# A change to a kernel

A Trainium2 kernel in raw Bass. Each change is traced through the code before it is run; then its result is given, and at the end why.

## The inputs

The reference program's inputs, by name, type and shape:

~~~text
x: float32 [8, 512, 512]
ctx_1024: float32 [8, 77, 512]
L0_ffn_w1: float32 [2048, 512]
L0_ffn_b1: float32 [2048]
L0_ffn_w2: float32 [512, 2048]
L0_ffn_b2: float32 [512]
~~~

## The kernel

This version passes the check below. Parts that the changes do not touch are left out, as marked.

~~~python
import concourse.bass as bass
from concourse import mybir
from concourse.alu_op_type import AluOpType as ALU
from contextlib import ExitStack
ACT = mybir.ActivationFunctionType
AX = mybir.AxisListType.X
F32 = mybir.dt.float32
BF16 = mybir.dt.bfloat16
P = 128
B, S, D = 8, 512, 512
T = 77
FF = 2048
Q = S // P
K = D // P
NF = FF // P
NT = B * Q
BIG = 1.0e30
EPS_LN = 1.0e-5
EPS_Q = 1.0e-8
MAGIC = 12582912.0
TWO23 = 8388608.0
C = P // B
CW = S // C + 1
SK = T + C - 1
RW = CW + 1
LAST = S - 1 - (C - 1) * CW
PAD = C * CW
DIAG = 40.0
OUT = 128.0
def constants(np):
    p = np.arange(P)
    c = RW - np.arange(RW, dtype=np.float32)
    step = np.eye(P) + np.where((p[:, None] // C == p[None, :] // C) & (p[:, None] == p[None, :] + 1), 1 / OUT, 0)
    first = np.where(p % C == 0, 0, BIG)
    begin = np.where(p % C == C - 1, RW - 1 - LAST, 0)
    return {
        "identity": np.eye(P, dtype=np.float32),
        "walk_step": step.astype(np.float32),
        "codes": np.broadcast_to(np.concatenate([c, c + DIAG]), (P, 2 * RW)).astype(np.float32).copy(),
        "ends": np.stack([first, begin], 1).astype(np.float32),
    }
WB = 8
RECIP_BITS = float(0x7EF311C3)
I32 = mybir.dt.int32
def build(nc, x, ctx_in, w1, b1, w2, b2, identity, walk_step, codes_in, ends_in, out):
    with ExitStack() as stack:
        def sb(name, shape, dt=F32):
            return stack.enter_context(nc.sbuf_tensor(name, shape, dt))
        def sem(name):
            return stack.enter_context(nc.semaphore(name))
# ... lines 51 to 54 left out
        ctx_rows = sb("ctx_rows", [P, B, D])
        ybuf = sb("ybuf", [P, 4, 512])
        ident = sb("ident", [P, P])
        identb = sb("identb", [P, P], BF16)
        walk = sb("walk", [P, P], BF16)
        codes = sb("codes", [P, 2 * RW])
        ends = sb("ends", [P, 2])
        stats = sb("stats", [P, 2, Q, 6])
        mv = sb("mv", [P, 2, Q, 2])
        small = sb("small", [P, 2, 7, Q])
        aa = sb("aa", [P, B])
        tiny = sb("tiny", [P, 1])
        magic = sb("magic", [P, 1])
        walked = sb("walked", [P, SK], BF16)
        wcodes = sb("wcodes", [P, 4, SK], BF16)
        span = sb("span", [P, 2, P])
        rmax = sb("rmax", [P, 2, Q])
        part = sb("part", [P, 8])
        ymax = sb("ymax", [P, NT + 4])
        wsc = sb("wsc", [P, 3, 20])
        bcol = sb("bcol", [P, NF + K])
        aff = sb("aff", [P, 6, NF])
        qrow = sb("qrow", [1, 8])
        qsc = sb("qsc", [P, 2, 2])
        onesr = sb("onesr", [1, P])
        hmax = sb("hmax", [P, B * 4 + 3])
        x2_dram = nc.dram_tensor("x2_dram", (B, P, Q, D), F32, kind="Internal").ap()
        h_dram = nc.dram_tensor("h_dram", (4, P, NF * S), F32, kind="Internal").ap()
        cost_dram = nc.dram_tensor("cost_dram", (B, C * (SK + 1) * CW), F32, kind="Internal").ap()
        s2_dram = nc.dram_tensor("s2_dram", (K, P), F32, kind="Internal").ap()
        b2_dram = nc.dram_tensor("b2_dram", (K, P), F32, kind="Internal").ap()
        half = 2 * NF * S
        X = big[:, 0:half].rearrange("p (b q d) -> p b q d", b=B, q=Q)
        Y2T = big[:, half:2 * half].rearrange("p (b k s) -> p b k s", b=B, k=K)
        H = big[:, :].rearrange("p (n f s) -> p n f s", n=4, f=NF)
        o = half
        R = big[:, o:o + (SK + 2) * RW]
        o += (SK + 2) * RW
        M = big[:, o:o + SK * RW]
        o += SK * RW
        COST = big[:, o:o + SK * CW]
        o += SK * CW
        L = big[:, o:o + SK * RW]
        o += SK * RW
        F = big[:, o:o + SK * RW]
        o += SK * RW
        assert o <= 2 * half
        ctxT = F[:, 0:K * B * T].rearrange("p (k n) -> p k n", k=K)
        dist = [z[:, 0:4 * PAD].rearrange("p (n s) -> p n s", n=4) for z in (R, M)]
        bbw = R[:, 4 * PAD:4 * PAD + 2 * Q * T].rearrange("p (n q i) -> p n q i", n=2, q=Q)
# ... lines 105 to 107 left out
        HI, MID, LO = [xq_store[0:T, 2048 * n:2048 * n + 2048].bitcast(BF16).rearrange("p (b d) -> p b d", b=B)
                       for n in range(3)]
        RAW = xq_store[:, :].rearrange("p (n s) -> p n s", n=NF)
        XQ = xq_store[:, :].bitcast(BF16).rearrange("p (b k s) -> p b k s", b=B, k=K)
        HQ = xq_store[:, :].bitcast(BF16).rearrange("p (n f s) -> p n f s", n=2, f=NF)
        Y = w1q_store[:, :].rearrange("p (n q d) -> p n q d", n=2, q=Q)
        YT = w2q_store[:, :].rearrange("p (n k s) -> p n k s", n=2, k=K)
        W1 = w1q_store[:, :].bitcast(BF16).rearrange("p (k f) -> p k f", k=K)
        W2 = w2q_store[:, :].bitcast(BF16).rearrange("p (f d) -> p f d", f=NF)
        XB = w1q_store[:, :].rearrange("p (n q d) -> p n q d", n=2, q=Q)
# ... lines 118 to 120 left out
        bank = [stack.enter_context(nc.psum_tensor(f"bank{n}", [P, 512], F32)) for n in range(8)]
# ... lines 122 to 126 left out
        s_aa = sem("s_aa")
        s_sq = sem("s_sq")
        s_e = sem("s_e")
# ... lines 130 to 137 left out
        s_tiny = sem("s_tiny")
        s_wmax = sem("s_wmax")
        s_ctp = sem("s_ctp")
        s_ctc = sem("s_ctc")
        s_var = sem("s_var")
        s_sd = sem("s_sd")
        s_y = sem("s_y")
        s_ytp = sem("s_ytp")
        s_ytc = sem("s_ytc")
        s_bb = sem("s_bb")
        s_d = sem("s_d")
        s_d2 = sem("s_d2")
        s_s0 = sem("s_s0")
        s_rc = sem("s_rc")
        s_c = sem("s_c")
        s_v = sem("s_v")
        s_wt = sem("s_wt")
        s_wq = sem("s_wq")
        s_wtp = sem("s_wtp")
        s_wtc = sem("s_wtc")
        s_dp = sem("s_dp")
        s_look = sem("s_look")
# ... lines 160 to 192 left out
        s_xbb = sem("s_xbb")
        s_l2 = sem("s_l2")
        s_o = sem("s_o")
        s_sum = sem("s_sum")
        s_out = [sem(f"s_out{n}") for n in range(2)]
        s_s2w = sem("s_s2w")
        s_s2r = sem("s_s2r")
        s_b1 = sem("s_b1")
        s_rows = sem("s_rows")
# ... lines 202 to 210 left out
        def _(sp):
            sp.dma_start(X[:, 0, :, :], x_v[0]).then_inc(s_x[0], 16)
            for dst, src in ((ident[:, :], identity), (ybuf[:, 0, 0:P], walk_step), (codes[:, :], codes_in),
                             (ends[:, :], ends_in)):
                sp.dma_start(dst, src).then_inc(s_const, 16)
            sp.dma_start(ctx_rows[0:T, :, :], ctx_in.rearrange("b i d -> i b d")).then_inc(s_ctx, 16)
            for b in range(1, 3):
                sp.dma_start(X[:, b, :, :], x_v[b]).then_inc(s_x[b], 16)
# ... lines 219 to 223 left out
            with nc.allow_non_contiguous_dma(reason="2048 words, off the critical path"):
                sp.dma_start(bcol[:, 0:NF], b1.rearrange("(n p) -> p n", p=P)).then_inc(s_b1, 16)
                sp.dma_start(bcol[:, NF:NF + K], b2.rearrange("(n p) -> p n", p=P)).then_inc(s_b1, 16)
            sp.wait_ge(s_zero, 1)
            for b in range(B):
                sp.dma_start(cost_dram[b, 0:C * SK * CW].rearrange("(c t) -> c t", c=C),
                             COST[C * b:C * b + C, :]).then_inc(s_gz, 16)
            sp.dma_start(cost_dram[:, C * SK * CW:].rearrange("b (o n) -> (b o) n", o=1),
                         COST[0:B, 0:C * CW]).then_inc(s_gz, 16)
            sp.wait_ge(s_gz, 16 * (B + 1))
            def read_costs(b):
                sp.wait_ge(s_gw[b % 2], 16 * (b // 2 + 1))
                sp.dma_start(COST[C * b:C * b + C, :],
                             cost_dram[b, 0:C * SK * CW].rearrange("(c t) -> c t", c=C)).then_inc(s_cost, 16)
            for b in range(B):
                sp.wait_ge(s_c, b + 1)
                skewed = cost_dram[b].rearrange("(c z) -> c z", c=C)[:, 0:T * CW]
                sp.dma_start(skewed.rearrange("c (i j) -> i c j", j=CW),
                             dist[b % 2][0:T, 3, :].rearrange("i (c j) -> i c j", j=CW)).then_inc(s_gw[b % 2], 16)
                if b >= 1:
                    read_costs(b - 1)
            read_costs(B - 1)
# ... lines 246 to 251 left out
            sp.wait_ge(s_lo, B)
            sp.dma_start(s2row, s2_dram.rearrange("n (o p) -> o (n p)", o=1).broadcast_to([P, D])).then_inc(s_s2r, 16)
            for n in range(4):
                for g in range(4):
# ... lines 256 to 258 left out
            for i in range(B):
# ... lines 260 to 262 left out
                if i >= 2:
                    sp.wait_ge(s_out[i % 2], 16 * (i // 2))
                sp.dma_start(XB[:, i % 2, :, :], x2_dram[order[i]]).then_inc(s_xb[i % 2], 16)
                if i == 0:
                    sp.wait_ge(s_rows, 1)
                    with nc.allow_non_contiguous_dma(reason="512 words"):
                        sp.dma_start(b2_dram.rearrange("n p -> p n"), aff[:, 1, 0:K]).then_inc(s_b2w, 16)
                    sp.wait_ge(s_b2w, 16)
                    sp.dma_start(b2row, b2_dram.rearrange("n (o p) -> o (n p)", o=1)
                                 .broadcast_to([P, D])).then_inc(s_b2r, 16)
                if i < 4:
                    for g in range(4):
# ... lines 275 to 277 left out
                        sp.dma_start(H[:, i, 4 * g:4 * g + 4, :],
                                     h_dram[i, :, g * 2048:g * 2048 + 2048]).then_inc(s_hre[i], 16)
                if i >= 1:
                    sp.wait_ge(s_sum, Q * i)
                    sp.dma_start(out_v[order[i - 1]], XB[:, (i - 1) % 2, :, :]).then_inc(s_out[(i - 1) % 2], 16)
            for q in range(Q):
                sp.wait_ge(s_sum, Q * (B - 1) + q + 1)
                sp.dma_start(out_v[order[B - 1]][:, q, :], XB[:, (B - 1) % 2, q, :]).then_inc(s_out[(B - 1) % 2], 16)
            sp.wait_ge(s_out[0], 16 * B // 2)
            sp.wait_ge(s_out[1], 16 * (B // 2 - 1 + Q))
        @block.gpsimd
        def _(pool):
            g = nc.gpsimd
            g.memset(COST, 0.0).then_inc(s_zero, 1)
            g.memset(tiny[:, :], 1e-30).then_inc(s_tiny, 1)
            g.memset(onesr[:, :], 1.0).then_inc(s_tiny, 1)
            g.memset(magic[:, :], MAGIC).then_inc(s_tiny, 1)
            for n in range(2):
                g.memset(dist[n][0:T, 3, S:PAD], BIG).then_inc(s_tiny, 1)
            pool.wait_ge(s_const, 64)
            g.tensor_copy(identb[:, :], ident[:, :]).then_inc(s_tiny, 1)
            g.tensor_copy(walk[:, :], ybuf[:, 0, 0:P]).then_inc(s_tiny, 1)
            pool.wait_ge(s_tiny, 7)
            for b in range(B):
                t = dist[b % 2][0:T]
                pool.wait_ge(s_sq, b + 1)
                g.tensor_tensor(t[:, 2, 0:S], t[:, 0, 0:S], t[:, 2, 0:S], ALU.subtract).then_inc(s_v, 1)
                pool.wait_ge(s_v, b + 1)
                pool.wait_ge(s_rc, b + 1)
                g.tensor_tensor(t[:, 2, 0:S], t[:, 2, 0:S], t[:, 3, 0:S], ALU.mult).then_inc(s_e, 1)
            for n in range(2 * NF):
                pool.wait_ge(s_wt, n + 1)
                if n >= 8:
                    pool.wait_ge(s_wtp, n - 7)
                g.tensor_scalar(wqb[:, n % 8, :], RAW[:, n % NF, :], -MAGIC, 1.0, ALU.add,
                                ALU.mult).then_inc(s_wq, 1)
                if n in (NF + 3, NF + 7):
                    for b in range(n - NF - 3, n - NF + 1):
                        pool.wait_ge(s_hi, b + 1)
                        g.tensor_tensor(ctx_rows[0:T, b, :], ctx_rows[0:T, b, :], HI[:, b, :],
                                        ALU.subtract).then_inc(s_r1, 1)
                if n in (NF + 11, NF + 15):
                    pool.wait_ge(s_wq, NF + 12)
                    for b in range(n - NF - 11, n - NF - 7):
                        pool.wait_ge(s_mid, b + 1)
                        g.tensor_tensor(LO[:, b, :], ctx_rows[0:T, b, :], MID[:, b, :], ALU.subtract).then_inc(s_lo, 1)
            for b in range(B):
                pool.wait_ge(s_ab, b + 1)
                if b >= 2:
                    pool.wait_ge(s_ex, Q * (b - 1))
                g.tensor_tensor(path[b % 2], spans[0], spans[1], ALU.mult).then_inc(s_path, 1)
            pool.wait_ge(s_qs, 1)
            for b in range(1, B, 2):
                pool.wait_ge(s_y2c, (b + 1) * K)
                for k in range(K):
                    ins = g.tensor_scalar(Y2T[:, b, k, :], Y2T[:, b, k, :], qsc[:, 0, 1:2], MAGIC, ALU.mult, ALU.add)
                ins.then_inc(s_xg, 1)
            pool.wait_ge(s_b2r, 16)
            for i in range(B):
                pool.wait_ge(s_xb[i % 2], 16 * (i // 2 + 1))
                for q in range(Q):
                    g.tensor_tensor(XB[:, i % 2, q, :], XB[:, i % 2, q, :], b2row, ALU.add).then_inc(s_xbb, 1)
                for q in range(Q):
                    n = i * Q + q
                    pool.wait_ge(s_xbb, n + 1)
                    pool.wait_ge(s_o, n + 1)
                    g.tensor_tensor(XB[:, i % 2, q, :], XB[:, i % 2, q, :], ybuf[:, q, :], ALU.add).then_inc(s_sum, 1)
        @block.scalar
        def _(act):
            a = nc.scalar
            ID = ACT.Identity
            for n in range(2 * K):
                act.wait_ge(s_ctp, n + 1)
                k, h = n // 2, n % 2
                a.activation(ctxT[:, k, 4 * T * h:4 * T * h + 4 * T], bank[n % 4][:, 0:4 * T], ID).then_inc(s_ctc, 1)
            def root(n, wait):
                act.wait_ge(s_var, wait)
                a.activation(small[:, n % 2, 1, :], small[:, n % 2, 0, :], ACT.Sqrt).then_inc(s_sd, 1)
            def costs(b):
                t = dist[b % 2][0:T]
                act.wait_ge(s_d, b + 1)
                if b >= 2:
                    act.wait_ge(s_c, b - 1)
                a.activation(t[:, 0, 0:S], bank[4 + b % 2][0:T, :], ACT.Relu, bias=aa[0:T, b:b + 1],
                             scale=-2.0).then_inc(s_d2, 1)
                act.wait_ge(s_d2, b + 1)
                a.activation(t[:, 1, 0:S], t[:, 0, 0:S], ACT.Sqrt, bias=tiny[0:T, :]).then_inc(s_s0, 1)
                act.wait_ge(s_s0, b + 1)
                a.activation(t[:, 2, 0:S], t[:, 1, 0:S], ACT.Square).then_inc(s_sq, 1)
            act.wait_ge(s_tiny, 7)
            root(0, 1)
            for b in range(B):
                if b >= 2:
                    act.wait_ge(s_aa, b - 1)
                a.activation(ybuf[0:T, 1 + b % 2, :], ctx_rows[0:T, b, :], ACT.Square,
                             accum_out=aa[0:T, b:b + 1]).then_inc(s_aa, 1)
            act.wait_ge(s_aa, B)
            root(1, 2)
            for b in range(B):
                if b >= 2:
                    act.wait_ge(s_d, b - 1)
                for k in range(K):
                    act.wait_ge(s_ytp, b * K + k + 1)
                    a.activation(YT[:, b % 2, k, :], bank[k][:, :], ID).then_inc(s_ytc, 1)
                if b >= 1:
                    costs(b - 1)
                if b + 2 < B:
                    root(b, b + 3)
            costs(B - 1)
            def weights(n):
                if n >= NF and n % 4 == 0:
                    act.wait_ge(s_wmax, 2 + (n - NF) // 4)
                col = n if n < NF else NF + (n - NF) // 4
                a.activation(RAW[:, n % NF, :], RAW[:, n % NF, :], ID, bias=magic[:, :],
                             scale=wsc[:, 2, col:col + 1]).then_inc(s_wt, 1)
            def turned(m):
                act.wait_ge(s_wtp, m + 1)
                src = bank[m % 4][:, 0:256].bitcast(BF16).rearrange("p (k f) -> p k f", k=4)
                if m < NF:
                    dst = W1[:, :, m * P:m * P + P]
                else:
                    dt_, h = (m - NF) // 4, (m - NF) % 4
                    dst = W2[:, 4 * h:4 * h + 4, dt_ * P:dt_ * P + P]
                a.activation(dst, src, ID).then_inc(s_wtc, 1)
            act.wait_ge(s_wmax, 1)
            for n in range(NF + 2):
# ... lines 404 to 407 left out
            for t in range(5):
# ... lines 409 to 411 left out
                if t == 0:
                    act.wait_ge(s_wq, NF + 4)
                    for b in range(B):
                        a.activation(HI[:, b, :], ctx_rows[0:T, b, :], ID).then_inc(s_hi, 1)
                else:
                    for n in range(NF + 4 * t - 4, NF + 4 * t):
                        turned(n)
                if t == 1:
                    act.wait_ge(s_wq, NF + 8)
                    for b in range(B):
                        act.wait_ge(s_r1, b + 1)
                        a.activation(MID[:, b, :], ctx_rows[0:T, b, :], ID).then_inc(s_mid, 1)
            with nc.allow_non_contiguous_dma(reason="512 words, off the critical path"):
                act.dma_start(s2_dram.rearrange("n p -> p n"), wsc[:, 1, NF:NF + 4]).then_inc(s_s2w, 16)
            def tokens_up(b):
                a.activation(Y2T[:, b, :, :], Y2T[:, b, :, :], ID, bias=magic[:, :],
                             scale=qsc[:, 0, 1:2]).then_inc(s_xt, 1)
# ... lines 429 to 462 left out
            for i in range(B):
                for g in range(4):
                    if i >= 4:
                        act.wait_ge(s_hre[i - 4], 64)
                    for f, m in [(f, 1) for f in range(4)] if i + g == 0 else [(4 * g, 4)]:
                        a.activation(H[:, i % 4, f:f + m, :], H[:, i % 4, f:f + m, :], ID,
                                     bias=magic[:, :], scale=qsc[:, 1, 1:2]).then_inc(s_ht, 1)
        @block.vector
        def _(dve):
            v = nc.vector
            chain = [0]
            def link(ins):
                chain[0] += 1
                ins.then_inc(s_dve, 1)
                dve.wait_ge(s_dve, chain[0])
            smalls = [0]
            def small_done(ins):
                smalls[0] += 1
                ins.then_inc(s_small, 1)
            def after_small():
                dve.wait_ge(s_small, smalls[0])
            def one_bn(b, q, src, base):
                v.bn_stats(stats[:, b % 2, q, :], src).then_inc(s_stat, 1)
            def rsqrt_step(b, n):
                m = small[:, b % 2]
                after_small()
                if n == 0:
                    small_done(v.reciprocal(m[:, 2, :], m[:, 1, :]))
                elif n == 1:
                    small_done(v.tensor_tensor(m[:, 3, :], m[:, 2, :], m[:, 2, :], ALU.mult))
                elif n == 2:
                    small_done(v.tensor_tensor(m[:, 3, :], m[:, 3, :], m[:, 0, :], ALU.mult))
                elif n == 3:
                    small_done(v.tensor_scalar(m[:, 3, :], m[:, 3, :], -0.5, 1.5, ALU.mult, ALU.add))
                else:
                    small_done(v.tensor_tensor(m[:, 5, :], m[:, 2, :], m[:, 3, :], ALU.mult))
            def variance(b, n):
                dve.wait_ge(s_stat, n)
                for q in range(Q):
                    v.bn_aggr(mv[:, b % 2, q, :], stats[:, b % 2, q, :]).then_inc(s_small, 1)
                smalls[0] += Q
                after_small()
                v.tensor_scalar(small[:, b % 2, 0, :], mv[:, b % 2, :, 1], EPS_LN, None, ALU.add).then_inc(s_var, 1)
            def w1_max(n):
                if n % 8 == 0:
                    dve.wait_ge(s_raw[n // 8], 16)
                v.tensor_reduce(wsc[:, 0, n:n + 1], RAW[:, n, :], AX, ALU.max,
                                apply_absolute_value=True).then_inc(s_dve, 1)
                chain[0] += 1
            for b in range(B + 4):
                p = b - 1
                if b < B:
                    dve.wait_ge(s_x[b], 16)
                for q in range(Q):
                    if b < B:
                        v.bn_stats(stats[:, b % 2, q, :], X[:, b, q, :]).then_inc(s_stat, 1)
                    if 0 <= p < B:
                        if q == 0:
                            dve.wait_ge(s_sd, p + 1)
                        rsqrt_step(p, q)
                if 0 <= p < B:
                    rsqrt_step(p, 4)
                    m = small[:, p % 2]
                    after_small()
                    small_done(v.tensor_tensor(m[:, 4, :], m[:, 5, :], m[:, 5, :], ALU.mult))
                if b < B:
                    variance(b, Q * (b + 1))
                if 0 <= p < B:
                    if p >= 2:
                        dve.wait_ge(s_ytp, K * (p - 1))
                    for q in range(Q):
                        v.tensor_scalar(Y[:, p % 2, q, :], X[:, p, q, :], mv[:, p % 2, q, 0:1], m[:, 5, q:q + 1],
                                        ALU.subtract, ALU.mult).then_inc(s_y, 1)
                    after_small()
                    small_done(v.tensor_tensor(m[:, 4, :], m[:, 4, :], mv[:, p % 2, :, 1], ALU.mult))
                if b - 3 >= 0 and b - 3 < B:
                    n = b - 3
                    t = dist[n % 2][0:T]
                    dve.wait_ge(s_s0, n + 1)
                    if n >= 2:
                        dve.wait_ge(s_gw[n % 2], 16 * (n // 2))
                    v.tensor_scalar(t[:, 3, 0:S].bitcast(I32), t[:, 1, 0:S].bitcast(I32), -1.0, RECIP_BITS, ALU.mult,
                                    ALU.add).then_inc(s_rc, 1)
                if 3 <= b < 11:
                    w1_max(2 * (b - 3))
                if 0 <= p < B:
                    after_small()
                    if p >= 2:
                        dve.wait_ge(s_d, p - 1)
                    v.tensor_scalar(bbw[:, p % 2, :, :], m[:, 4, :].unsqueeze(2).broadcast_to([P, Q, T]), -0.5 * D,
                                    None, ALU.mult).then_inc(s_bb, 1)
                if 3 <= b < 11:
                    w1_max(2 * (b - 3) + 1)
                if b - 3 >= 0 and b - 3 < B:
                    dve.wait_ge(s_e, n + 1)
                    v.scalar_tensor_tensor(out=t[:, 3, 0:S], in0=t[:, 1, 0:S], scalar=2.0, in1=t[:, 2, 0:S],
                                           op0=ALU.mult, op1=ALU.add).then_inc(s_c, 1)
            dve.wait_ge(s_dve, chain[0])
            link(v.tensor_scalar(wsc[:, 1, 0:NF], wsc[:, 0, 0:NF], EPS_Q, 1.0 / 127.0, ALU.max, ALU.mult))
            v.reciprocal(wsc[:, 2, 0:NF], wsc[:, 1, 0:NF]).then_inc(s_wmax, 1)
            def row(t, a, n):
                return R[:, t * RW + a:t * RW + a + n]
            left = [C * (i // C) + (i % C - 1) % C for i in range(32)]
# ... lines 566 to 574 left out
            chain[0] += 2
            v.tensor_tensor(M[:, 0:CW], row(0, 1, CW), row(0, 0, CW), ALU.min).then_inc(s_dp, 1)
            dve.wait_ge(s_cost, 16 * B)
            for t in range(SK):
                dve.wait_ge(s_dp, 1 + 3 * t)
                v.tensor_tensor_scan(row(t + 1, 1, CW), M[:, t * CW:t * CW + CW], COST[:, t * CW:t * CW + CW],
                                     row(t + 1, 0, 1), ALU.min, ALU.add).then_inc(s_dp, 1)
                v.tensor_tensor(F3[:, t, 1:RW], row(t, 0, CW), row(t, 1, CW), ALU.is_le).then_inc(s_dve, 1)
                dve.wait_ge(s_dp, 2 + 3 * t)
                if t + 1 < SK:
                    v.tensor_tensor(M[:, (t + 1) * CW:(t + 2) * CW], row(t + 1, 1, CW), row(t + 1, 0, CW),
                                    ALU.min).then_inc(s_dp, 1)
                    v.stream_shuffle(row(t + 2, 0, 1), row(t + 1, CW, 1), left).then_inc(s_dp, 1)
                v.tensor_tensor(L3[:, t, 1:RW], row(t + 1, 0, CW), M[:, t * CW:t * CW + CW],
                                ALU.is_lt).then_inc(s_dve, 1)
# ... lines 590 to 592 left out
            def way_on(k, n):
# ... lines 594 to 597 left out
                if n == 0:
                    v.scalar_tensor_tensor(out=F3[:, a:e, 1:RW], in0=F3[:, a:e, 1:RW], scalar=DIAG + 1,
                                           in1=codes[:, 1:RW].unsqueeze(1).broadcast_to([P, e - a, CW]),
                                           op0=ALU.mult, op1=ALU.add).then_inc(s_way, 1)
                elif n == 1:
                    dve.wait_ge(s_way, 3 * k + 1)
# ... lines 604 to 635 left out
            for n in range(SK):
# ... lines 637 to 642 left out
                v.scalar_tensor_tensor(out=junk, in0=both, scalar=at,
                                       in1=N3[:, t, :].unsqueeze(1).broadcast_to([P, 2, RW]), op0=ALU.is_equal,
                                       op1=ALU.mult, accum_out=walked[:, t:t + 1]).then_inc(s_look, 1)
                if n % WB < 3:
                    way_on(n // WB + 1, n % WB)
# ... lines 648 to 653 left out
            link(v.tensor_tensor(wcodes[:, 2, :], wcodes[:, 0, :], wcodes[:, 1, :], ALU.add))
            link(v.tensor_scalar(wcodes[:, 1, :], walked[:, :], DIAG + 0.5, -DIAG - 1, ALU.is_ge, ALU.mult))
            v.tensor_tensor(wcodes[:, 3, :], walked[:, :], wcodes[:, 1, :], ALU.add).then_inc(s_dsk, 1)
            dve.wait_ge(s_dskp, 1)
            link(v.tensor_copy(span[0:T, :, :], bank[7][0:T, 0:2 * P].rearrange("p (n c) -> p n c", n=2)))
            def on_path(b):
                c3 = codes[0:T, 1:RW].unsqueeze(1).broadcast_to([T, C, CW])
                sp3 = span[0:T, :, :].rearrange("p n (c b) -> p n b c", b=B)
                if b >= 1:
                    dve.wait_ge(s_path, b)
                for n, op in ((0, ALU.is_ge), (1, ALU.is_le)):
                    ins = v.tensor_tensor(spans[n].rearrange("p (c j) -> p c j", c=C), c3,
                                          sp3[:, n, b, :].unsqueeze(2).broadcast_to([T, C, CW]), op)
                ins.then_inc(s_ab, 1)
            on_path(0)
            on_path(1)
            for b in range(B + 1):
# ... lines 671 to 674 left out
                for q in range(Q):
                    n = b * Q + q
                    if b < B:
                        dve.wait_ge(s_ex, n + 1)
                        v.tensor_tensor_reduce(X[:, b, q, :], bank[4 + n % 4][:, :], X[:, b, q, :], 1.0, -3.0e38,
                                               ALU.add, ALU.max, rmax[:, b % 2, q:q + 1]).then_inc(s_x2, 1)
                    if p >= 0:
                        if q == 0:
                            dve.wait_ge(s_sd, B + p + 1)
                        rsqrt_step(p, q)
                for q in range(Q):
# ... lines 686 to 703 left out
            def step_size(n, src):
                v.tensor_reduce(ymax[:, NT + n:NT + n + 1], src, AX, ALU.max).then_inc(s_mx, 1)
                dve.wait_ge(s_mxp, n + 1)
                link(v.tensor_reduce(qrow[:, 0:1], bank[7][0:1, 0:P], AX, ALU.max))
                link(v.tensor_scalar(qrow[:, 1:2], qrow[:, 0:1], EPS_Q, 1.0 / 255.0, ALU.max, ALU.mult))
                v.reciprocal(qrow[:, 2:3], qrow[:, 1:2]).then_inc(s_qr, 1)
                dve.wait_ge(s_qb, n + 1)
                v.tensor_copy(qsc[:, n, :], bank[6][:, 0:2]).then_inc(s_qs, 1)
                dve.wait_ge(s_qs, n + 1)
            def on_grid(dst, bias, scale, t, done):
                link(v.reciprocal(t[0], scale))
                link(v.tensor_tensor(t[0], bias, t[0], ALU.mult))
                link(v.scalar_tensor_tensor(out=t[1], in0=t[0], scalar=-1.0, in1=t[0], op0=ALU.mult, op1=ALU.max))
                link(v.tensor_scalar(t[2], t[1], TWO23, TWO23, ALU.add, ALU.subtract))
                link(v.tensor_tensor(t[3], t[1], t[2], ALU.subtract))
                link(v.scalar_tensor_tensor(out=t[3], in0=t[1], scalar=TWO23, in1=t[3], op0=ALU.is_ge, op1=ALU.mult))
                link(v.tensor_tensor(t[2], t[2], t[3], ALU.add))
                link(v.tensor_scalar(t[0], t[0], 0.0, 2.0, ALU.is_ge, ALU.mult))
                link(v.scalar_tensor_tensor(out=t[2], in0=t[0], scalar=-1.0, in1=t[2], op0=ALU.add, op1=ALU.mult))
                v.tensor_tensor(dst, t[2], scale, ALU.mult).then_inc(done, 1)
            step_size(0, ymax[:, 0:NT])
            def tokens_down(b):
                dve.wait_ge(s_xg if b % 2 else s_xt, b // 2 + 1)
                v.tensor_scalar(XQ[:, b, :, :], Y2T[:, b, :, :], MAGIC, 0.0, ALU.subtract, ALU.max).then_inc(s_xq, 1)
            dve.wait_ge(s_wtp, 2 * NF)
            tokens_down(0)
# ... lines 730 to 739 left out
            for f in range(NF - 4, NF):
                dve.wait_ge(s_h, (B - 1) * NF + f + 1)
                n = B * 4 - 1 + f - (NF - 4)
                v.tensor_reduce(hmax[:, n:n + 1], H[:, (B - 1) % 4, f, :], AX, ALU.max).then_inc(s_hm, 1)
            dve.wait_ge(s_hm, B * 4 + 3)
            step_size(1, hmax[:, :])
            link(v.tensor_scalar(aff[:, 0, 0:K], wsc[:, 1, NF:NF + K], qsc[:, 1, 0:1], None, ALU.mult))
            on_grid(aff[:, 1, 0:K], bcol[:, NF:NF + K], aff[:, 0, 0:K], [aff[:, 2 + i, 0:K] for i in range(4)], s_rows)
            dve.wait_ge(s_s2r, 16)
            def hidden(i):
                for g in range(4):
                    if i >= 2 and g == 0:
                        dve.wait_ge(s_l2, Q * (i - 1))
                    for f, m in [(f, 1) for f in range(4)] if i + g == 0 else [(4 * g, 4)]:
                        dve.wait_ge(s_ht, f + 1 if m == 1 else 4 * i + g + 4)
                        v.tensor_scalar(HQ[:, i % 2, f:f + m, :], H[:, i % 4, f:f + m, :], MAGIC, 255.0,
                                        ALU.subtract, ALU.min).then_inc(s_hq, 1)
            hidden(0)
            link(v.tensor_scalar(s2row, s2row, qsc[:, 1, 0:1], None, ALU.mult))
            for i in range(B):
                if i + 1 < B:
                    hidden(i + 1)
                for q in range(Q):
                    n = i * Q + q
                    dve.wait_ge(s_l2, n + 1)
                    if n >= 4:
                        dve.wait_ge(s_sum, n - 3)
                    v.tensor_tensor(ybuf[:, q, :], bank[n % 4][:, :], s2row, ALU.mult).then_inc(s_o, 1)
        @block.tensor
        def _(pe):
            t = nc.tensor
            pe.wait_ge(s_ctx, 16)
            pe.wait_ge(s_const, 64)
            for n in range(2 * K):
                k, h = n // 2, n % 2
                if n >= 4:
                    pe.wait_ge(s_ctc, n - 3)
                for j in range(4):
                    last = t.transpose(bank[n % 4][:, T * j:T * j + T],
                                       ctx_rows[0:T, 4 * h + j, k * P:k * P + P], ident[0:T, 0:T])
                last.then_inc(s_ctp, 1)
            def turn(b):
                for k in range(K):
                    if b == 0 and k == 0:
                        pe.wait_ge(s_ctc, 2 * K)
                    if b >= 1:
                        pe.wait_ge(s_ytc, (b - 1) * K + k + 1)
                    for q in range(Q):
                        if k == 0:
                            pe.wait_ge(s_y, b * Q + q + 1)
                        last = t.transpose(bank[k][:, q * P:q * P + P], Y[:, b % 2, q, k * P:k * P + P], ident[:, :])
                    last.then_inc(s_ytp, 1)
            def distances(b):
                d = bank[4 + b % 2][0:T, :]
                pe.wait_ge(s_ytc, (b + 1) * K)
                if b >= 2:
                    pe.wait_ge(s_d2, b - 1)
                pe.wait_ge(s_bb, b + 1)
                for k in range(K):
                    t.matmul(d, ctxT[:, k, b * T:b * T + T], YT[:, b % 2, k, :], start=(k == 0), stop=False)
                for q in range(Q):
                    last = t.matmul(d[:, q * P:q * P + P], bbw[:, b % 2, q, :], ident[:, :], start=False,
                                    stop=(q == Q - 1))
                last.then_inc(s_d, 1)
            for b in range(B):
                turn(b)
                if b >= 1:
                    distances(b - 1)
            distances(B - 1)
            def turn_weights(n, k):
                if k == 0:
                    pe.wait_ge(s_wq, n + 1)
                    if n == 0:
                        pe.wait_ge(s_ytc, B * K)
                    if n >= 4:
                        pe.wait_ge(s_wtc, n - 3)
                ins = t.transpose(bank[n % 4][:, 64 * k:64 * k + 64].bitcast(BF16), wqb[:, n % 8, k * P:k * P + P],
                                  identb[:, :])
                if k == 3:
                    ins.then_inc(s_wtp, 1)
# ... lines 820 to 822 left out
            for n in range(SK - 1):
                c = SK - 1 - n
                pe.wait_ge(s_look, n + 1)
                t.matmul(bank[6][:, c - 1:c], walk[:, :], walked[:, c:c + 1], start=True, stop=True).then_inc(s_step, 1)
                if n >= 31:
                    turn_weights(NF + (n - 31) // 4, (n - 31) % 4)
# ... lines 829 to 831 left out
            for n in range(2):
                for c in range(C):
                    last = t.matmul(bank[7][0:T, n * P + c * B:n * P + c * B + B], wcodes[:, 2 + n, c:c + T],
                                    identb[:, c:c + C * (B - 1) + 1:C], start=True, stop=True)
            last.then_inc(s_dskp, 1)
            def gather(b):
                pe.wait_ge(s_path, b + 1)
                pe.wait_ge(s_lo, b + 1)
                for q in range(Q):
# ... lines 841 to 845 left out
                    for part_, first in ((HI, True), (MID, False), (LO, False)):
                        last = t.matmul(bank[4 + n % 4][:, :], path[b % 2][:, q * P:q * P + P], part_[:, b, :],
                                        start=first, stop=(part_ is LO))
                    last.then_inc(s_ex, 1)
            def turn2(b):
                for k in range(K):
                    if b == 0 and k == 0:
                        pe.wait_ge(s_wtc, 2 * NF)
                    if b >= 1:
                        pe.wait_ge(s_y2c, (b - 1) * K + k + 1)
                    for q in range(Q):
                        if k == 0:
                            pe.wait_ge(s_y2, b * Q + q + 1)
                        last = t.transpose(bank[k][:, q * P:q * P + P], ybuf[:, q, k * P:k * P + P], ident[:, :])
                    last.then_inc(s_y2p, 1)
            def spread(n):
                pe.wait_ge(s_mx, n + 1)
                t.transpose(bank[7][0:1, 0:P], ymax[:, NT + n:NT + n + 1], ident[:, :]).then_inc(s_mxp, 1)
                pe.wait_ge(s_qr, n + 1)
                t.matmul(bank[6][:, 0:2], onesr[:, :], qrow[:, 1:3], start=True, stop=True).then_inc(s_qb, 1)
# ... lines 866 to 907 left out
_INS = ["x", "ctx_1024", "L0_ffn_w1", "L0_ffn_b1", "L0_ffn_w2", "L0_ffn_b2"]
def kernel(**inputs):
# ... lines 910 to 918 left out
    for name, a in arrays.items():
        args.append(nc.dram_tensor(name, a.shape, mybir.dt.from_np(a.dtype), kind="ExternalInput").ap())
    out = nc.dram_tensor("out_0", (B, S, D), F32, kind="ExternalOutput").ap()
# ... lines 922 to 925 left out
~~~

## The check

Each version is built for the chip and then run in the instruction-level simulator with its race detector on. The run must end, and the outputs must be finite and agree with the reference within bounds. A version can fail by a data race, a semaphore race, a deadlock, NaN or inf, wrong values, a read of memory that it has not written, or a refusal by the build. The simulator fills memory that was never written with NaN and refuses most reads of bytes that still belong to an earlier tile.

## Change 1, to the kernel above

~~~diff
--- before.py
+++ after.py
@@ -40,7 +40,7 @@
         "ends": np.stack([first, begin], 1).astype(np.float32),
     }
 WB = 8
-RECIP_BITS = float(0x7EF311C3)
+RECIP_BITS = float(0x7E7311C3)
 I32 = mybir.dt.int32
 def build(nc, x, ctx_in, w1, b1, w2, b2, identity, walk_step, codes_in, ends_in, out):
     with ExitStack() as stack:
@@ -67,7 +67,8 @@
         magic = sb("magic", [P, 1])
         walked = sb("walked", [P, SK], BF16)
         wcodes = sb("wcodes", [P, 4, SK], BF16)
-        span = sb("span", [P, 2, P])
+        span = sb("span", [P, 2, P], BF16)
+        codesb = sb("codesb", [P, RW], BF16)
         rmax = sb("rmax", [P, 2, Q])
         part = sb("part", [P, 8])
         ymax = sb("ymax", [P, NT + 4])
@@ -150,6 +151,8 @@
         s_s0 = sem("s_s0")
         s_rc = sem("s_rc")
         s_c = sem("s_c")
+        s_c_last = sem("s_c_last")
+        s_sum_last = sem("s_sum_last")
         s_v = sem("s_v")
         s_wt = sem("s_wt")
         s_wq = sem("s_wq")
@@ -236,7 +239,10 @@
                 sp.dma_start(COST[C * b:C * b + C, :],
                              cost_dram[b, 0:C * SK * CW].rearrange("(c t) -> c t", c=C)).then_inc(s_cost, 16)
             for b in range(B):
-                sp.wait_ge(s_c, b + 1)
+                if b < B - 1:
+                    sp.wait_ge(s_c, b + 1)
+                else:
+                    sp.wait_ge(s_c_last, 1)
                 skewed = cost_dram[b].rearrange("(c z) -> c z", c=C)[:, 0:T * CW]
                 sp.dma_start(skewed.rearrange("c (i j) -> i c j", j=CW),
                              dist[b % 2][0:T, 3, :].rearrange("i (c j) -> i c j", j=CW)).then_inc(s_gw[b % 2], 16)
@@ -281,7 +287,10 @@
                     sp.wait_ge(s_sum, Q * i)
                     sp.dma_start(out_v[order[i - 1]], XB[:, (i - 1) % 2, :, :]).then_inc(s_out[(i - 1) % 2], 16)
             for q in range(Q):
-                sp.wait_ge(s_sum, Q * (B - 1) + q + 1)
+                if q < Q - 1:
+                    sp.wait_ge(s_sum, Q * (B - 1) + q + 1)
+                else:
+                    sp.wait_ge(s_sum_last, 1)
                 sp.dma_start(out_v[order[B - 1]][:, q, :], XB[:, (B - 1) % 2, q, :]).then_inc(s_out[(B - 1) % 2], 16)
             sp.wait_ge(s_out[0], 16 * B // 2)
             sp.wait_ge(s_out[1], 16 * (B // 2 - 1 + Q))
@@ -297,14 +306,17 @@
             pool.wait_ge(s_const, 64)
             g.tensor_copy(identb[:, :], ident[:, :]).then_inc(s_tiny, 1)
             g.tensor_copy(walk[:, :], ybuf[:, 0, 0:P]).then_inc(s_tiny, 1)
-            pool.wait_ge(s_tiny, 7)
-            for b in range(B):
+            g.tensor_copy(codesb[:, :], codes[:, 0:RW]).then_inc(s_tiny, 1)
+            pool.wait_ge(s_tiny, 8)
+            for b in range(B - 1):
                 t = dist[b % 2][0:T]
                 pool.wait_ge(s_sq, b + 1)
                 g.tensor_tensor(t[:, 2, 0:S], t[:, 0, 0:S], t[:, 2, 0:S], ALU.subtract).then_inc(s_v, 1)
                 pool.wait_ge(s_v, b + 1)
                 pool.wait_ge(s_rc, b + 1)
                 g.tensor_tensor(t[:, 2, 0:S], t[:, 2, 0:S], t[:, 3, 0:S], ALU.mult).then_inc(s_e, 1)
+                pool.wait_ge(s_e, b + 1)
+                g.tensor_tensor(t[:, 3, 0:S], t[:, 1, 0:S], t[:, 2, 0:S], ALU.add).then_inc(s_c, 1)
             for n in range(2 * NF):
                 pool.wait_ge(s_wt, n + 1)
                 if n >= 8:
@@ -337,7 +349,7 @@
                 pool.wait_ge(s_xb[i % 2], 16 * (i // 2 + 1))
                 for q in range(Q):
                     g.tensor_tensor(XB[:, i % 2, q, :], XB[:, i % 2, q, :], b2row, ALU.add).then_inc(s_xbb, 1)
-                for q in range(Q):
+                for q in range(Q if i < B - 1 else Q - 1):
                     n = i * Q + q
                     pool.wait_ge(s_xbb, n + 1)
                     pool.wait_ge(s_o, n + 1)
@@ -346,15 +358,12 @@
         def _(act):
             a = nc.scalar
             ID = ACT.Identity
-            for n in range(2 * K):
-                act.wait_ge(s_ctp, n + 1)
-                k, h = n // 2, n % 2
-                a.activation(ctxT[:, k, 4 * T * h:4 * T * h + 4 * T], bank[n % 4][:, 0:4 * T], ID).then_inc(s_ctc, 1)
             def root(n, wait):
                 act.wait_ge(s_var, wait)
                 a.activation(small[:, n % 2, 1, :], small[:, n % 2, 0, :], ACT.Sqrt).then_inc(s_sd, 1)
             def costs(b):
                 t = dist[b % 2][0:T]
+                act.wait_ge(s_aa, b + 1)
                 act.wait_ge(s_d, b + 1)
                 if b >= 2:
                     act.wait_ge(s_c, b - 1)
@@ -364,14 +373,12 @@
                 a.activation(t[:, 1, 0:S], t[:, 0, 0:S], ACT.Sqrt, bias=tiny[0:T, :]).then_inc(s_s0, 1)
                 act.wait_ge(s_s0, b + 1)
                 a.activation(t[:, 2, 0:S], t[:, 1, 0:S], ACT.Square).then_inc(s_sq, 1)
-            act.wait_ge(s_tiny, 7)
             root(0, 1)
-            for b in range(B):
-                if b >= 2:
-                    act.wait_ge(s_aa, b - 1)
-                a.activation(ybuf[0:T, 1 + b % 2, :], ctx_rows[0:T, b, :], ACT.Square,
-                             accum_out=aa[0:T, b:b + 1]).then_inc(s_aa, 1)
-            act.wait_ge(s_aa, B)
+            for n in range(2 * K):
+                act.wait_ge(s_ctp, n + 1)
+                k, h = n // 2, n % 2
+                a.activation(ctxT[:, k, 4 * T * h:4 * T * h + 4 * T], bank[n % 4][:, 0:4 * T], ID).then_inc(s_ctc, 1)
+            act.wait_ge(s_tiny, 8)
             root(1, 2)
             for b in range(B):
                 if b >= 2:
@@ -379,6 +386,10 @@
                 for k in range(K):
                     act.wait_ge(s_ytp, b * K + k + 1)
                     a.activation(YT[:, b % 2, k, :], bank[k][:, :], ID).then_inc(s_ytc, 1)
+                if b >= 2:
+                    act.wait_ge(s_aa, b - 1)
+                a.activation(ybuf[0:T, 1 + b % 2, :], ctx_rows[0:T, b, :], ACT.Square,
+                             accum_out=aa[0:T, b:b + 1]).then_inc(s_aa, 1)
                 if b >= 1:
                     costs(b - 1)
                 if b + 2 < B:
@@ -509,6 +520,27 @@
                 v.tensor_reduce(wsc[:, 0, n:n + 1], RAW[:, n, :], AX, ALU.max,
                                 apply_absolute_value=True).then_inc(s_dve, 1)
                 chain[0] += 1
+            def normalized(p):
+                m = small[:, p % 2]
+                if p >= 2:
+                    dve.wait_ge(s_ytp, K * (p - 1))
+                for q in range(Q):
+                    v.tensor_scalar(Y[:, p % 2, q, :], X[:, p, q, :], mv[:, p % 2, q, 0:1], m[:, 5, q:q + 1],
+                                    ALU.subtract, ALU.mult).then_inc(s_y, 1)
+                after_small()
+                small_done(v.tensor_tensor(m[:, 4, :], m[:, 4, :], mv[:, p % 2, :, 1], ALU.mult))
+            def rsqrt_end(p):
+                m = small[:, p % 2]
+                rsqrt_step(p, 4)
+                after_small()
+                small_done(v.tensor_tensor(m[:, 4, :], m[:, 5, :], m[:, 5, :], ALU.mult))
+            def half_square(p):
+                m = small[:, p % 2]
+                after_small()
+                if p >= 2:
+                    dve.wait_ge(s_d, p - 1)
+                v.tensor_scalar(bbw[:, p % 2, :, :], m[:, 4, :].unsqueeze(2).broadcast_to([P, Q, T]), -0.5 * D,
+                                None, ALU.mult).then_inc(s_bb, 1)
             for b in range(B + 4):
                 p = b - 1
                 if b < B:
@@ -516,25 +548,23 @@
                 for q in range(Q):
                     if b < B:
                         v.bn_stats(stats[:, b % 2, q, :], X[:, b, q, :]).then_inc(s_stat, 1)
-                    if 0 <= p < B:
+                    if 1 <= p < B:
                         if q == 0:
                             dve.wait_ge(s_sd, p + 1)
                         rsqrt_step(p, q)
-                if 0 <= p < B:
-                    rsqrt_step(p, 4)
-                    m = small[:, p % 2]
-                    after_small()
-                    small_done(v.tensor_tensor(m[:, 4, :], m[:, 5, :], m[:, 5, :], ALU.mult))
+                if 1 <= p < B:
+                    rsqrt_end(p)
                 if b < B:
                     variance(b, Q * (b + 1))
-                if 0 <= p < B:
-                    if p >= 2:
-                        dve.wait_ge(s_ytp, K * (p - 1))
+                if b == 0:
+                    dve.wait_ge(s_sd, 1)
                     for q in range(Q):
-                        v.tensor_scalar(Y[:, p % 2, q, :], X[:, p, q, :], mv[:, p % 2, q, 0:1], m[:, 5, q:q + 1],
-                                        ALU.subtract, ALU.mult).then_inc(s_y, 1)
-                    after_small()
-                    small_done(v.tensor_tensor(m[:, 4, :], m[:, 4, :], mv[:, p % 2, :, 1], ALU.mult))
+                        rsqrt_step(0, q)
+                    rsqrt_end(0)
+                    normalized(0)
+                    half_square(0)
+                if 1 <= p < B:
+                    normalized(p)
                 if b - 3 >= 0 and b - 3 < B:
                     n = b - 3
                     t = dist[n % 2][0:T]
@@ -545,18 +575,16 @@
                                     ALU.add).then_inc(s_rc, 1)
                 if 3 <= b < 11:
                     w1_max(2 * (b - 3))
-                if 0 <= p < B:
-                    after_small()
-                    if p >= 2:
-                        dve.wait_ge(s_d, p - 1)
-                    v.tensor_scalar(bbw[:, p % 2, :, :], m[:, 4, :].unsqueeze(2).broadcast_to([P, Q, T]), -0.5 * D,
-                                    None, ALU.mult).then_inc(s_bb, 1)
+                if 1 <= p < B:
+                    half_square(p)
                 if 3 <= b < 11:
                     w1_max(2 * (b - 3) + 1)
-                if b - 3 >= 0 and b - 3 < B:
-                    dve.wait_ge(s_e, n + 1)
-                    v.scalar_tensor_tensor(out=t[:, 3, 0:S], in0=t[:, 1, 0:S], scalar=2.0, in1=t[:, 2, 0:S],
-                                           op0=ALU.mult, op1=ALU.add).then_inc(s_c, 1)
+                if b - 3 == B - 1:
+                    dve.wait_ge(s_sq, B)
+                    dve.wait_ge(s_rc, B)
+                    link(v.tensor_tensor(t[:, 2, 0:S], t[:, 0, 0:S], t[:, 2, 0:S], ALU.subtract))
+                    link(v.tensor_tensor(t[:, 2, 0:S], t[:, 2, 0:S], t[:, 3, 0:S], ALU.mult))
+                    v.tensor_tensor(t[:, 3, 0:S], t[:, 1, 0:S], t[:, 2, 0:S], ALU.add).then_inc(s_c_last, 1)
             dve.wait_ge(s_dve, chain[0])
             link(v.tensor_scalar(wsc[:, 1, 0:NF], wsc[:, 0, 0:NF], EPS_Q, 1.0 / 127.0, ALU.max, ALU.mult))
             v.reciprocal(wsc[:, 2, 0:NF], wsc[:, 1, 0:NF]).then_inc(s_wmax, 1)
@@ -657,7 +685,7 @@
             dve.wait_ge(s_dskp, 1)
             link(v.tensor_copy(span[0:T, :, :], bank[7][0:T, 0:2 * P].rearrange("p (n c) -> p n c", n=2)))
             def on_path(b):
-                c3 = codes[0:T, 1:RW].unsqueeze(1).broadcast_to([T, C, CW])
+                c3 = codesb[0:T, 1:RW].unsqueeze(1).broadcast_to([T, C, CW])
                 sp3 = span[0:T, :, :].rearrange("p n (c b) -> p n b c", b=B)
                 if b >= 1:
                     dve.wait_ge(s_path, b)
@@ -743,9 +771,6 @@
                 v.tensor_reduce(hmax[:, n:n + 1], H[:, (B - 1) % 4, f, :], AX, ALU.max).then_inc(s_hm, 1)
             dve.wait_ge(s_hm, B * 4 + 3)
             step_size(1, hmax[:, :])
-            link(v.tensor_scalar(aff[:, 0, 0:K], wsc[:, 1, NF:NF + K], qsc[:, 1, 0:1], None, ALU.mult))
-            on_grid(aff[:, 1, 0:K], bcol[:, NF:NF + K], aff[:, 0, 0:K], [aff[:, 2 + i, 0:K] for i in range(4)], s_rows)
-            dve.wait_ge(s_s2r, 16)
             def hidden(i):
                 for g in range(4):
                     if i >= 2 and g == 0:
@@ -754,7 +779,12 @@
                         dve.wait_ge(s_ht, f + 1 if m == 1 else 4 * i + g + 4)
                         v.tensor_scalar(HQ[:, i % 2, f:f + m, :], H[:, i % 4, f:f + m, :], MAGIC, 255.0,
                                         ALU.subtract, ALU.min).then_inc(s_hq, 1)
+                    if i + g == 0:
+                        link(v.tensor_scalar(aff[:, 0, 0:K], wsc[:, 1, NF:NF + K], qsc[:, 1, 0:1], None, ALU.mult))
+                        on_grid(aff[:, 1, 0:K], bcol[:, NF:NF + K], aff[:, 0, 0:K],
+                                [aff[:, 2 + i, 0:K] for i in range(4)], s_rows)
             hidden(0)
+            dve.wait_ge(s_s2r, 16)
             link(v.tensor_scalar(s2row, s2row, qsc[:, 1, 0:1], None, ALU.mult))
             for i in range(B):
                 if i + 1 < B:
@@ -765,6 +795,10 @@
                     if n >= 4:
                         dve.wait_ge(s_sum, n - 3)
                     v.tensor_tensor(ybuf[:, q, :], bank[n % 4][:, :], s2row, ALU.mult).then_inc(s_o, 1)
+            dve.wait_ge(s_o, NT)
+            dve.wait_ge(s_xbb, NT)
+            v.tensor_tensor(XB[:, (B - 1) % 2, Q - 1, :], XB[:, (B - 1) % 2, Q - 1, :], ybuf[:, Q - 1, :],
+                            ALU.add).then_inc(s_sum_last, 1)
         @block.tensor
         def _(pe):
             t = nc.tensor
@@ -791,21 +825,20 @@
                     last.then_inc(s_ytp, 1)
             def distances(b):
                 d = bank[4 + b % 2][0:T, :]
-                pe.wait_ge(s_ytc, (b + 1) * K)
                 if b >= 2:
                     pe.wait_ge(s_d2, b - 1)
-                pe.wait_ge(s_bb, b + 1)
                 for k in range(K):
-                    t.matmul(d, ctxT[:, k, b * T:b * T + T], YT[:, b % 2, k, :], start=(k == 0), stop=False)
-                for q in range(Q):
-                    last = t.matmul(d[:, q * P:q * P + P], bbw[:, b % 2, q, :], ident[:, :], start=False,
-                                    stop=(q == Q - 1))
+                    if k == K - 1:
+                        pe.wait_ge(s_bb, b + 1)
+                        for q in range(Q):
+                            t.matmul(d[:, q * P:q * P + P], bbw[:, b % 2, q, :], ident[:, :], start=False, stop=False)
+                    pe.wait_ge(s_ytc, b * K + k + 1)
+                    last = t.matmul(d, ctxT[:, k, b * T:b * T + T], YT[:, b % 2, k, :], start=(k == 0),
+                                    stop=(k == K - 1))
                 last.then_inc(s_d, 1)
             for b in range(B):
                 turn(b)
-                if b >= 1:
-                    distances(b - 1)
-            distances(B - 1)
+                distances(b)
             def turn_weights(n, k):
                 if k == 0:
                     pe.wait_ge(s_wq, n + 1)
~~~

### Trace

1. The hunks in order.
- `RECIP_BITS` changes from 0x7EF311C3 to 0x7E7311C3.
- `span` becomes BF16, and `codesb` [P, 34] BF16 is new.
- Semaphores `s_c_last` and `s_sum_last` are new.
- SP waits on `s_c_last` for b=7, and on `s_sum_last` for the last q.
- Pool adds the `codesb` copy (`s_tiny` reaches 8), stops its distance loop at b=6, and performs the final add into t[:, 3]. It leaves out the last XB sum.
- ACT runs `root(0, 1)` first, then the ctxT copies. The squares move into the b loop, and `costs` waits on `s_aa`.
- DVE runs item 0's normalization in trip 0, takes no `s_e` wait, and does cost 7 itself. `on_path` reads `codesb`. `on_grid` moves into `hidden(0)`. DVE adds the last sum.
- PE puts the bbw matmuls before k=3, and `distances(b)` follows `turn(b)`.

2. Does the new constant keep the costs usable? The difference is 0x00800000, one exponent step, so the guess becomes half a reciprocal. The old result was 2s + (d - s²)r, and the new one is s + (d - s²)r/2, half of it. All real costs halve together, so every comparison in the DP keeps its sense. The pad stays BIG. The low bits 0x11C3 are unchanged, so the fp32 immediate rounds alike. What remains is rounding, including the new summation order in `distances`, which matters only at a near tie.

3. Is BF16 enough for `span` and `codesb`? CW is 33 and RW is 34, so codes are integers 1 to 34. `span` copies products of `wcodes`, already BF16, with a 0/1 `identb` column set, so one term survives and is exact in BF16. SBUF use falls by 512 bytes for `span` and rises by 68 for `codesb`. The copy from PSUM has an SBUF destination, which is legal.

4. Who writes `codesb` before `on_path`? `g.tensor_copy(codesb[:, :], codes[:, 0:RW])` follows `pool.wait_ge(s_const, 64)`. Pool's `wait_ge(s_tiny, 8)` counts 3 constants, 2 pads and 3 copies, which is 8. DVE reaches it through `s_cost`, which SP's `s_c` waits put behind Pool.

5. Pool's distance loop. Trip 0: wait `s_sq` 1, subtract, `s_v` 1, `s_rc` 1, multiply, `s_e` 1, add into t[:, 3], `s_c` 1. The multiply's read of t[:, 3] is closed by `pool.wait_ge(s_e, b + 1)`. Trip 2 reuses dist[0]. DVE overwrites t[:, 3] only after `s_gw[0]` 16, and that DMA was issued after `s_c` 1. ACT rewrites t[:, 0] in `costs(2)` after `s_c` 1, when Pool has finished all its reads of trip 0. Trip 6 brings `s_c` to 7, and the largest printed wait is SP's 7 for b=6.

6. Item 7 on DVE, at b=10: n=7, t = dist[1]. `s_gw[1]` needs 48, supplied by b=1, 3, 5. Then come `s_sq` 8 and `s_rc` 8, two linked operations and the add with `s_c_last`. Pool's last use of dist[1] was b=5, covered because `costs(7)` waited on `s_c` 6. SP then waits on `s_c_last` 1. The operands all start at partition 0, so the Trainium skill's VectorE warning about two SBUF inputs in different quadrants does not apply.

7. Which order went away with `dve.wait_ge(s_e, n + 1)`? It used to place all Pool reads of dist[0] (R) and dist[1] (M) before the DP setup. Now DVE's printed waits at b=10 reach only Pool's b=5: `s_sq` 8 leads to `s_c` 6. Pool's b=6 reads R[0:T, 0:512] as t[:, 0]. Can DVE's first write of row 0, at R[:, 0:34], run beside them? The setup is in lines 566 to 574, left out, and may hold an `s_gw[0]` wait that would close it through `s_c` 7. The printed `s_cost` 128 wait closes every scan write, since it follows b=6's DMA. The printed M[:, 0:33] write falls on row 0 of dist[1], last read by DVE itself. So no printed line writes R early, and this stays the open risk.

8. DVE trip 0: `variance(0, 4)` increments `s_var`. ACT's `root(0, 1)` is now first and gives `s_sd` 1. `rsqrt_step(0, 2)` reads small[:, 0, 0], whose writer is ordered through `s_var` and `s_sd`. `rsqrt_end` waits for field 5 before squaring, so `normalized(0)` reads landed bytes. Its last product waits too, and `half_square(0)` follows `after_small()`. Trip 1 has p=0 and skips. Trip 2 waits `s_sd` 2, given by `root(1, 2)` after trip 1's variance.

9. ACT squares: b=0 and 1 have no wait, and b=2 waits `s_aa` 1 for ybuf row 1. `costs(b - 1)` waits `s_aa` b, already issued, and `costs(7)` waits 8. ctx_rows is present, since the ctxT copies waited on `s_ctp`. Row 0 of ybuf, holding walk_step, is untouched. ACT waits `s_tiny` 8 before `tiny` is read.

10. Does the new PE order lock up? Take b=3. `turn(3)` needs `normalized(3)` in DVE trip 4, which needs `s_ytp` 8 (`turn(1)`) and `s_sd` 4 (ACT trip 1). `distances(3)` needs `s_d2` 2 from `costs(1)` in ACT trip 2, which needs `s_d` 2. It needs `s_bb` 4, `half_square(3)` in DVE trip 4, whose earlier wait is `s_s0` 2, again `costs(1)`, and `s_d` 2. It needs `s_ytc` 13 to 16 from ACT trip 3, which first waits `s_d` 2. Nothing points forward. For b=7, DVE trip 8 waits `s_s0` 6 from `costs(5)` in ACT trip 6, also behind it. For b=0, `s_bb` 1 comes in DVE trip 0.

11. PSUM group: k=0 has start=True over bank 4 or 5; k=1, 2, the four bbw pieces and k=3 accumulate without start. The Trainium skill says a write without first_mm adds where the bit is set, which k=0 did for all 512 columns. ACT reads only after `s_d`, and reuse waits `s_d2`. YT[b % 2] is rewritten after `s_d` b-1.

12. `hidden(0)`: after g=0 come the aff operations. The comprehension's `i` is local to it, so `hidden`'s index survives. `s_rows` needs no SP action first, and the first four hidden pieces use resident H. `s_s2r` 16 is still waited before s2row is scaled.

13. Last sum: Pool stops at `s_sum` 31. SP's waits are at most 31, and DVE's is at most 28. DVE waits `s_o` 32 for its own ybuf write and `s_xbb` 32 for Pool's addition, then increments `s_sum_last`. SP stores q=3 after that; `s_out[1]` still reaches 16·7.

14. Weighing: the printed waits, buffers and values are consistent. The riskiest new access is Pool's b=6 use of dist[0] in R against the DP setup. The scan writes are closed by `dve.wait_ge(s_cost, 16 * B)`; the row 0 setup is unseen. If that setup lacks a wait, a data race would come first; a near-tie flip in values is much less likely. The forecast is a pass.

Verdict before the run: it passes the check (chance of passing: 75 in 100).

### Result

The version passed the check.

## Why change 1 passed

A near version failed with a semaphore race:

~~~text
SemaphoreRace: DVE (I-1703) increments semaphore 140:s_c from 7 to 8 and is not ordered after SP (I-103)'s wait for it >= 7, which can be met by Pool (I-306) (incremented it to 7) and also by this update: on hardware the wait may pass after either.
~~~

From that version to this one:

~~~diff
--- before.py
+++ after.py
@@ -152,4 +152,6 @@
         s_rc = sem("s_rc")
         s_c = sem("s_c")
+        s_c_last = sem("s_c_last")
+        s_sum_last = sem("s_sum_last")
         s_v = sem("s_v")
         s_wt = sem("s_wt")
@@ -238,5 +240,8 @@
                              cost_dram[b, 0:C * SK * CW].rearrange("(c t) -> c t", c=C)).then_inc(s_cost, 16)
             for b in range(B):
-                sp.wait_ge(s_c, b + 1)
+                if b < B - 1:
+                    sp.wait_ge(s_c, b + 1)
+                else:
+                    sp.wait_ge(s_c_last, 1)
                 skewed = cost_dram[b].rearrange("(c z) -> c z", c=C)[:, 0:T * CW]
                 sp.dma_start(skewed.rearrange("c (i j) -> i c j", j=CW),
@@ -283,5 +288,8 @@
                     sp.dma_start(out_v[order[i - 1]], XB[:, (i - 1) % 2, :, :]).then_inc(s_out[(i - 1) % 2], 16)
             for q in range(Q):
-                sp.wait_ge(s_sum, Q * (B - 1) + q + 1)
+                if q < Q - 1:
+                    sp.wait_ge(s_sum, Q * (B - 1) + q + 1)
+                else:
+                    sp.wait_ge(s_sum_last, 1)
                 sp.dma_start(out_v[order[B - 1]][:, q, :], XB[:, (B - 1) % 2, q, :]).then_inc(s_out[(B - 1) % 2], 16)
             sp.wait_ge(s_out[0], 16 * B // 2)
@@ -577,5 +585,5 @@
                     link(v.tensor_tensor(t[:, 2, 0:S], t[:, 0, 0:S], t[:, 2, 0:S], ALU.subtract))
                     link(v.tensor_tensor(t[:, 2, 0:S], t[:, 2, 0:S], t[:, 3, 0:S], ALU.mult))
-                    v.tensor_tensor(t[:, 3, 0:S], t[:, 1, 0:S], t[:, 2, 0:S], ALU.add).then_inc(s_c, 1)
+                    v.tensor_tensor(t[:, 3, 0:S], t[:, 1, 0:S], t[:, 2, 0:S], ALU.add).then_inc(s_c_last, 1)
             dve.wait_ge(s_dve, chain[0])
             link(v.tensor_scalar(wsc[:, 1, 0:NF], wsc[:, 0, 0:NF], EPS_Q, 1.0 / 127.0, ALU.max, ALU.mult))
@@ -790,7 +798,6 @@
             dve.wait_ge(s_o, NT)
             dve.wait_ge(s_xbb, NT)
-            dve.wait_ge(s_sum, NT - 1)
             v.tensor_tensor(XB[:, (B - 1) % 2, Q - 1, :], XB[:, (B - 1) % 2, Q - 1, :], ybuf[:, Q - 1, :],
-                            ALU.add).then_inc(s_sum, 1)
+                            ALU.add).then_inc(s_sum_last, 1)
         @block.tensor
         def _(pe):
~~~

The easiest place to break is the cost handoff. Pool makes costs 0 to 6 and DVE makes cost 7, while SP waits for each before its store.

In the near version both engines incremented `s_c`. The message says DVE's update from 7 to 8 "is not ordered after" SP's wait for >= 7, which Pool's increment or DVE's can meet. The code bears this out. DVE's item 7 waits for `s_sq` 8, reached through `costs(7)` and `s_c` 6, and for `s_gw[1]` 48, given by stores 1, 3 and 5. Neither wait places Pool's seventh increment, or SP's wait for 7, before DVE's update. Had DVE come first, `s_c` could reach 7 while Pool still owed cost 6, and SP could store an unfinished `dist[0]` row 3. That outcome was not run.

`.then_inc(s_c_last, 1)` with `sp.wait_ge(s_c_last, 1)` keeps it right. `s_c` then has only Pool's seven ordered increments, and `s_c_last` has one producer. The rule that decides: where every increment is 1, an increment that a `wait_ge` does not count must be ordered after that wait or after the increments that the wait counts. In the old kernel DVE made all eight `s_c` increments, so one engine's order protected the counts.

On a chip. No chip run of this version is shown, and a pass in the simulator leaves that open.

The trace in hindsight. The forecast was right. Step 5 counted Pool's `s_c` to 7 with SP's largest wait at 7, and step 6 gave item 7 to `s_c_last`. Together they show the sound state, but no step asked what sharing `s_c` would do, although step 6 had the deciding fact that DVE reaches only `s_c` 6. Step 7 rested on left-out setup lines, and step 14 carried that doubt. The pass shows no reported race there in the simulator, though which unseen line orders it is not shown. The near-tie doubt of step 2 stayed within the check's bounds for this run.

To carry over. When the last item of a counted loop moves to another engine, check whether its increment is ordered, for every wait on the earlier counts, after that wait or after the increments that it counts. If it is ordered after neither, a shared semaphore can be satisfied by the wrong producer, and a separate one removes that.
